# A change to a kernel

A Trainium2 kernel in raw Bass. Each change is traced through the code before it is run; then its result is given, and at the end why.

## The inputs

From the reference program:

~~~python
kernel_name = 'mk_flamingo_gated_d1_seqx_r8_5c1ed3'
~~~

The reference program's inputs, by name, type and shape:

~~~text
x: float32 [32, 128, 128]
ctx_1024: float32 [32, 128, 128]
mask_BxSxS2_bk1: bool [32, 128, 128]
g_xattn: float32 [1]
g_ffn: float32 [1]
L0_xattn_Wq: float32 [128, 128]
L0_xattn_bq: float32 [128]
L0_xattn_Wk: float32 [128, 128]
L0_xattn_bk: float32 [128]
L0_xattn_Wv: float32 [128, 128]
L0_xattn_bv: float32 [128]
L0_xattn_Wo: float32 [128, 128]
L0_xattn_bo: float32 [128]
L0_ffn_Wg: float32 [128, 8]
L0_ffn_bg: float32 [8]
L0_ffn_Wt: float32 [128, 1]
L0_ffn_bt: float32 [1]
L0_ffn_W1: float32 [8, 128, 512]
L0_ffn_b1: float32 [8, 512]
L0_ffn_W2: float32 [8, 512, 128]
L0_ffn_b2: float32 [8, 128]
~~~

## The kernel

This version passes the check below. Parts that the changes do not touch are left out, as marked.

~~~python
from contextlib import ExitStack
import concourse.bass as bass
from concourse import mybir
F32 = mybir.dt.float32
F32R = mybir.dt.float32r
BF16 = mybir.dt.bfloat16
U8 = mybir.dt.uint8
I32 = mybir.dt.int32
ALU = mybir.AluOpType
ACT = mybir.ActivationFunctionType
AX = mybir.AxisListType
P = 128
B, S, D = 32, 128, 128
H, HD = 16, 8
E, FF = 8, 512
TOK = B * S
GB = 2
GT = GB * S
NG = B // GB
SLABS, ROWS = 4, 4
COMBOS = 4
FC = FF // P
CH = E * FC
BT = 512
NB = TOK // BT
TPB = BT // P
LAG = 4
HBUF = 8
NGATE = E + 1
EPS = 1e-5
SCALE = float(HD) ** -0.5
MASKED = -(2.0 ** 126)
MAX_THRESHOLD = 0.125
NW = 2 * E
BANKS = [["merged", "p23", "x2T", "gate"],
         ["p01", "p67", "heads"],
         ["inputs", "wo", "p45", "v"]]
OF_CUR = {"heads"}
OF_PRV = {"merged", "wo", "x2T", "gate"}
def bank_of(what):
    return [what in order for order in BANKS].index(True)
# ... lines 42 to 58 left out
def gated_block(nc, a):
# ... lines 60 to 62 left out
    with ctx:
        def sb(name, shape, dt, stack=ctx):
            return stack.enter_context(nc.sbuf_tensor(name, shape, dt))
        def sem(name):
            return ctx.enter_context(nc.semaphore(name))
        x_all = sb("x_all", [P, B, D], F32)
# ... lines 69 to 72 left out
        b1_sb = sb("b1_sb", [P, CH], F32)
        b2_sb = sb("b2_sb", [P, E], F32)
        ident = sb("ident_sb", [P, P], F32)
        ident_b = sb("ident_b", [P, P], BF16)
        gates = sb("gates", [P, 2], F32)
        tanh_g = sb("tanh_g", [P, 2], F32)
        def sa(name, shape, dt):
            return sb(name, shape, dt, phase_a)
# ... lines 81 to 125 left out
        rstd2 = sa("rstd2", [P, GB], F32)
        x2n = sa("x2n", [P, GB, D], F32)
        x2T = sa("x2T_sb", [P, GT], F32)
        w_raw = sa("w_raw", [P, 512], F32)
        logits = sa("logits", [P, B, NGATE], F32)
        g_max = sa("g_max", [P, B], F32)
        g_exp = sa("g_exp", [P, B, E], F32)
        g_sum = sa("g_sum", [P, B], F32)
        g_thr = sa("g_thr", [P, B], F32)
        w_parts = sa("w_parts", [P, B, 3 * E], BF16)
        phase_a.close()
        def sbb(name, shape, dt):
            return sb(name, shape, dt, phase_b)
        expert_wT = sbb("expert_wT", [P, TOK], BF16)
        sel_words = sbb("sel_words", [P, E * P // 4], I32)
        sel = sbb("sel_b", [P, E, P], BF16)
        h_sb = sbb("h_sb", [P, HBUF, BT], F32)
        h_high = sbb("h_high", [P, HBUF, BT], F32R)
        h_low = sbb("h_low", [P, HBUF, BT], F32R)
        w_row = sbb("w_row", [P, 2, BT], F32)
        weighted = sbb("weighted", [P, 2, BT], F32)
        yT = sbb("yT", [P, BT], F32)
        y_out = sbb("y_out", [P, TPB, D], F32)
        phase_b.close()
        psum_a = ExitStack()
        scores = psum_a.enter_context(nc.psum_tensor("scores", [P, 4, 512], F32))
        misc = psum_a.enter_context(nc.psum_tensor("misc", [P, 3, 512], F32))
        heads = psum_a.enter_context(nc.psum_tensor("heads", [P, GB, GT], F32))
        psum_a.close()
        psum_b = ExitStack()
        ps_h = psum_b.enter_context(nc.psum_tensor("ps_h", [P, 4, BT], F32))
        ps_w = psum_b.enter_context(nc.psum_tensor("ps_w", [P, BT], F32))
        ps_t = psum_b.enter_context(nc.psum_tensor("ps_t", [P, TPB, D], F32))
        ps_y = psum_b.enter_context(nc.psum_tensor("ps_y", [P, 2, BT], F32))
        psum_b.close()
        psum_g = ExitStack()
        ps_wT = psum_g.enter_context(nc.psum_tensor("ps_wT", [P, 4, 1024], BF16))
        psum_g.close()
        x_in = sem("x_in")
        x_rest_in = sem("x_rest_in")
        waited = sem("waited")
        wts_early_in = sem("wts_early_in")
        wts_in = sem("wts_in")
        ctx_in = sem("ctx_in")
        mask_in = sem("mask_in")
        w_in = sem("w_in")
        sel_in = sem("sel_in")
        const_pool = sem("const_pool")
        const_act = sem("const_act")
        bias_low_done = sem("bias_low_done")
        qk_w_done = sem("qk_w_done")
        ln1_stats = sem("ln1_stats")
        ln1_aggr = sem("ln1_aggr")
        ln1_pool = sem("ln1_pool")
        ln1_done = sem("ln1_done")
        pad_done = sem("pad_done")
# ... lines 182 to 211 left out
        x2high_done = sem("x2high_done")
        x2low_done = sem("x2low_done")
        masknxt_done = sem("masknxt_done")
        maskcur_done = sem("maskcur_done")
        wsplit_high = sem("wsplit_high")
        wsplit_done = sem("wsplit_done")
        g_dve = sem("g_dve")
        g_act = sem("g_act")
        g_full = sem("g_full")
        wT_zeroed = sem("wT_zeroed")
        g_copied = sem("g_copied")
        sel_done = sem("sel_done")
        h_full = sem("h_full")
        h_done = sem("h_done")
        high2_done = sem("high2_done")
        low2_done = sem("low2_done")
        w2_done = sem("w2_done")
        wrow_full = sem("wrow_full")
        wrow_done = sem("wrow_done")
        weighted_done = sem("weighted_done")
        added = sem("added")
        t_full = sem("t_full")
        t_read = sem("t_read")
        y_stored = sem("y_stored")
        block = ctx.enter_context(nc.Block())
        N_WTS_EARLY = 7 * 16
        N_WTS = 7 * 16
        def settle(eng):
            eng.sem_inc(waited, 1)
        def misc_wait_full(eng, what, it):
            k = bank_of(what)
            eng.wait_ge(misc_full[k], fills(what, it))
        def misc_wait_read(eng, what, it):
            k = bank_of(what)
            eng.wait_ge(misc_read[k], fills(what, it))
        def misc_wait_free(eng, what, it):
            k = bank_of(what)
            n = fills(what, it)
            if not (isinstance(n, int) and n == 1):
                eng.wait_ge(misc_read[k], n - 1)
        def last_heads(it):
            prv, cur, nxt = it
            if nxt is None and cur is None:
                return fills("heads", (NG - 2, NG - 1, None))
            return fills("p01" if nxt is not None else "heads", it) - 1
        def wait_count(eng, s, n):
            if not (isinstance(n, int) and n <= 0):
                eng.wait_ge(s, n)
        def fill_of(group, b, s):
            return group * (GB * SLABS // 2) + (b * (SLABS // 2) + s // 2 + 1)
        def loop(eng, body):
            body(None, None, 0)
            body(None, 0, 1)
            body(0, 1, 2)
            with eng.Fori(2, NG - 1) as cur:
                body(cur - 1, cur, cur + 1)
            body(NG - 2, NG - 1, None)
            body(NG - 1, None, None)
        def wait_spare_loads(eng):
            eng.wait_ge(ctx_in, 16 * (NG + 1))
            eng.wait_ge(mask_in, 16 * (NG + 1))
            eng.wait_ge(w_in, 16 * (NG + 1))
        def loop_b(eng, body):
            body(0)
            body(1)
            with eng.Fori(2, NB) as g:
                body(g)
        @block.sync
        def _(sp):
# ... lines 281 to 338 left out
                    sp.dma_start(k_cur[:].bitcast(F32), k_stack[:].bitcast(F32)).then_inc(kcur_in, 16)
                    for r in range(ROWS):
                        rows = slice(32 * r, 32 * r + 24)
                        sp.dma_start(q_masked[rows, :, r, :].bitcast(F32), q_stack[rows, :, :].bitcast(F32)).then_inc(qm_in, 16)
                    sp.wait_ge(maskcur_done, nxt + 1)
                    settle(sp)
                    sp.dma_start(mask_words[:], mask_v[at]).then_inc(mask_in, 16)
            loop(sp, body)
            out_v = a["out"].rearrange("(g t p) d -> g p t d", p=P, t=TPB)
            with sp.Fori(0, NB) as g:
                sp.wait_ge(t_read, g + 1)
                settle(sp)
                sp.dma_start(out_v[g], y_out[:]).then_inc(y_stored, 16)
            sp.wait_ge(y_stored, 16 * NB)
        @block.gpsimd
        def _(pool):
            nc.gpsimd.memset(power[:], -0.5).then_inc(const_pool, 1)
            nc.gpsimd.memset(v_pad[:], 0.0).then_inc(const_pool, 1)
            pool.wait_ge(const_pool, 2)
            vv = v_pad[:].rearrange("p b (hh o) c -> p (b hh) o c", o=2)
            nc.gpsimd.memset(vv[:, :, 0, 8:16], 1.0).then_inc(const_pool, 1)
            nc.gpsimd.memset(vv[:, :, 1, 24:32], 1.0).then_inc(const_pool, 1)
            nc.gpsimd.memset(k_masked[:].bitcast(F32), 0.0).then_inc(pad_done, 1)
            def first_norm(n, lo, hi):
                pool.wait_ge(ln1_aggr, hi)
                nc.gpsimd.tensor_scalar(rstd[:, lo:hi], mean_var[:, lo:hi, 1], EPS, 1.0, ALU.add, ALU.mult).then_inc(ln1_pool, 1)
                pool.wait_ge(ln1_pool, 4 * n + 1)
                nc.gpsimd.tensor_tensor(rstd[:, lo:hi], rstd[:, lo:hi], power[:, lo:hi], ALU.pow).then_inc(ln1_pool, 1)
                pool.wait_ge(ln1_pool, 4 * n + 2)
                nc.gpsimd.tensor_tensor(shift[:, lo:hi], mean_var[:, lo:hi, 0], rstd[:, lo:hi], ALU.mult).then_inc(ln1_pool, 1)
                pool.wait_ge(ln1_pool, 4 * n + 3)
                nc.gpsimd.tensor_scalar(shift[:, lo:hi], shift[:, lo:hi], -1.0, 0.0, ALU.mult, ALU.add).then_inc(ln1_pool, 1)
                pool.wait_ge(ln1_pool, 4 * n + 4)
            first_norm(0, 0, 2 * GB)
            for b in range(GB):
                nc.gpsimd.tensor_scalar(xn[:, b, :], x_all[:, b, :], rstd[:, b:b + 1], shift[:, b:b + 1],
                                        ALU.mult, ALU.add).then_inc(xn_done, 1)
            pool.wait_ge(wts_in, N_WTS)
            pool.wait_ge(qk_w_done, 1)
            nc.gpsimd.tensor_scalar(bo_row[:], bo_row[:], tanh_g[:, 0:1], 0.0, ALU.mult, ALU.add).then_inc(const_pool, 1)
            def body(prv, cur, nxt):
                if nxt is not None:
                    if cur is not None:
                        last = {None: (None, None, 0), 0: (None, 0, 1)}.get(prv if prv is None or isinstance(prv, int) else "x")
                        k = bank_of("inputs")
                        pool.wait_ge(misc_full[k], fills("inputs", last) if last else (cur - 1) * len(BANKS[k]) + fills("inputs", (0, 0, 0)))
                        settle(pool)
                        ts = bass.ds(cur * GB + GB, GB)
# ... lines 387 to 390 left out
                        nc.gpsimd.tensor_tensor(xn[:], xn[:], shift[:, ts].unsqueeze(2).to_broadcast([P, GB, D]),
                                                ALU.add).then_inc(xn_done, GB)
                if cur is not None:
                    if prv is not None:
                        misc_wait_read(pool, "wo", (prv, cur, nxt))
                        settle(pool)
                    nc.gpsimd.tensor_tensor(x_biased[:], x_all[:, bass.ds(cur * GB, GB), :],
                                            bo_row[:].unsqueeze(1).to_broadcast([P, GB, D]), ALU.add).then_inc(biased_done, 1)
                if prv is not None:
                    pool.wait_ge(var2_done, prv + 1)
                    settle(pool)
                    nc.gpsimd.tensor_tensor(rstd2[:], rstd2[:], power[:, 0:GB], ALU.pow).then_inc(rstd2_done, 1)
                if nxt is not None:
                    if cur is not None:
# ... lines 405 to 407 left out
                    settle(pool)
                    nc.gpsimd.tensor_copy(mask_nxt[:], mask_words[:].bitcast(U8)).then_inc(masknxt_done, 1)
                    pool.wait_ge(w_in, 16 * nxt + 16)
                    settle(pool)
                    nc.gpsimd.tensor_copy(w_high[:, bass.ds(nxt, 1), :], w_raw[:]).then_inc(wsplit_high, 1)
                    pool.wait_ge(wsplit_high, nxt + 1)
                    settle(pool)
                    nc.gpsimd.tensor_tensor(w_low[:, bass.ds(nxt, 1), :], w_raw[:],
                                            w_high[:, bass.ds(nxt, 1), :].bitcast(F32), ALU.subtract).then_inc(wsplit_done, 1)
                    if cur is not None:
                        pool.wait_ge(scoresT_full[1], fill_of(cur, GB - 1, SLABS - 1))
                        settle(pool)
                    nc.gpsimd.tensor_copy(mask_cur[:], mask_words[:].bitcast(U8)).then_inc(maskcur_done, 1)
                if cur is not None and prv is None:
                    first_norm(1, 2 * GB, B)
                if prv is not None:
                    pool.wait_ge(x2high_done, prv + 1)
                    settle(pool)
                    nc.gpsimd.tensor_tensor(x2_low[:, bass.ds(prv * GT, GT)], x2T[:],
                                            x2_high[:, bass.ds(prv * GT, GT)].bitcast(F32), ALU.subtract).then_inc(x2low_done, 1)
            pool.wait_ge(const_pool, 5)
            loop(pool, body)
            wait_spare_loads(pool)
            pool.wait_ge(x2high_done, NG)
            nc.gpsimd.memset(expert_wT[:], 0.0).then_inc(wT_zeroed, 1)
            nc.gpsimd.dma_start(sel_words[:], a["sel"]).then_inc(sel_in, 16)
            pool.wait_ge(sel_in, 16)
            nc.gpsimd.tensor_copy(sel[:].rearrange("p e m -> p (e m)"), sel_words[:].bitcast(U8)).then_inc(sel_done, 1)
            def body_b(g):
                for e in range(1, E):
                    pool.wait_ge(weighted_done, g * E + (e + 1))
                    if e > 1:
                        pool.wait_ge(added, g * (E - 1) + (e - 1))
                    nc.gpsimd.tensor_tensor(yT[:], yT[:], weighted[:, e % 2, :], ALU.add).then_inc(added, 1)
            loop_b(pool, body_b)
        @block.scalar
        def _(act):
            act.wait_ge(wts_early_in, N_WTS_EARLY)
            nc.scalar.activation(tanh_g[:], gates[:], ACT.Tanh).then_inc(qk_w_done, 1)
            nc.scalar.activation(wqk_high[:, SLABS * P:], wqk_raw[:, SLABS * P:], ACT.Copy).then_inc(qk_w_done, 1)
            nc.scalar.activation(wqk_high[:, 0:SLABS * P], wqk_raw[:, 0:SLABS * P], ACT.Copy).then_inc(qk_w_done, 1)
            nc.scalar.activation(wv_high[:], wv_raw, ACT.Copy).then_inc(qk_w_done, 1)
            nc.scalar.activation(ident_b[:], ident[:], ACT.Copy).then_inc(const_act, 1)
            nc.scalar.activation(masked_ident[:], ident[:], ACT.Copy, scale=MASKED).then_inc(const_act, 1)
            def exp_slab(cur, b, s):
                act.wait_ge(scoresT_full[s % 2], fill_of(cur, b, s))
                wait_count(act, pv_done[s // 2], cur * GB + b)
                nc.scalar.activation(probs[:, s // 2, (s % 2) * 4 * S:(s % 2 + 1) * 4 * S], scores[:, s % 2, :],
                                     ACT.Exp, scale=SCALE).then_inc(scoresT_read[s % 2], 1)
            def body(prv, cur, nxt):
                it = (prv, cur, nxt)
                def parts(i):
                    what = f"p{i}{i + 1}"
                    misc_wait_full(act, what, it)
                    if i >= SLABS:
                        misc_wait_read(act, f"p{i - 4}{i - 3}", it)
                    for k in range(2):
                        nc.scalar.activation(part[:, (i + k) % 4, :], misc[:, bank_of(what), k * GT:(k + 1) * GT], ACT.Identity,
                                             scale=low_rows[:, i + k:i + k + 1],
                                             bias=bqk_low[:, i + k:i + k + 1]).then_inc(part_done, 1)
                if nxt is not None:
                    misc_wait_full(act, "inputs", it)
                    nc.scalar.activation(inT_high[:], misc[:, bank_of("inputs"), :], ACT.Copy).then_inc(high_done, 1)
                if prv is not None:
                    misc_wait_full(act, "merged", it)
                    nc.scalar.activation(mergedT[:], misc[:, bank_of("merged"), 0:GT], ACT.Copy).then_inc(misc_read[0], 1)
                if nxt is not None:
                    if cur is None:
                        act.wait_ge(bias_low_done, 1)
                    parts(0)
                if cur is not None:
                    act.wait_ge(max_full, cur + 1)
                    wait_count(act, max_in, cur * 16)
                    nc.scalar.activation(maxT[:], heads[0:2 * H, 0, :], ACT.Copy).then_inc(maxT_done, 1)
                if nxt is not None:
                    parts(2)
# ... lines 484 to 490 left out
                if prv is not None:
                    misc_wait_full(act, "x2T", it)
                    wait_count(act, x2low_done, prv)
                    nc.scalar.activation(x2T[:], misc[:, bank_of("x2T"), 0:GT], ACT.Copy).then_inc(misc_read[0], 1)
                if prv is not None:
                    misc_wait_read(act, "x2T", it)
                    nc.scalar.activation(x2_high[:, bass.ds(prv * GT, GT)], x2T[:], ACT.Copy).then_inc(x2high_done, 1)
                if cur is not None:
                    act.wait_ge(pv_done[1], cur * GB + GB)
                    nc.scalar.activation(headsT[:], heads[:], ACT.Copy).then_inc(headsT_done, 1)
            loop(act, body)
            act.wait_ge(g_dve, 2)
            nc.scalar.activation(g_exp[:], g_exp[:], ACT.Exp).then_inc(g_act, 1)
            nc.scalar.activation(g_thr[:], logits[:, :, E], ACT.Exp, scale=-1.0).then_inc(g_act, 1)
            act.wait_ge(wT_zeroed, 1)
            for q in range(4):
                act.wait_ge(g_full, q + 1)
                nc.scalar.activation(expert_wT[0:3 * E, 1024 * q:1024 * (q + 1)], ps_wT[0:3 * E, q, :], ACT.Copy).then_inc(g_copied, 1)
            wait_spare_loads(act)
            act.wait_ge(wts_in, N_WTS)
            def body_b(g):
                for j in range(CH):
                    e = j // FC
                    act.wait_ge(h_full, g * CH + (j + 1))
                    wait_count(act, low2_done, g * CH + (j - HBUF + 1))
                    nc.scalar.activation(h_sb[:, j % HBUF, :], ps_h[:, j % 4, :], ACT.Gelu_apprx_tanh,
                                         bias=b1_sb[:, j:j + 1]).then_inc(h_done, 1)
                    if j % FC == 2:
                        act.wait_ge(wrow_full, g * E + (e + 1))
                        wait_count(act, weighted_done, g * E + (e - 1))
                        nc.scalar.activation(w_row[:, e % 2, :], ps_w[:], ACT.Copy).then_inc(wrow_done, 1)
            loop_b(act, body_b)
        @block.vector
        def _(dve):
            def ln1(lo, hi):
                for t in range(lo, hi):
                    nc.vector.bn_stats(stats[:, t, :], x_all[:, t, :]).then_inc(ln1_stats, 1)
                for t in range(lo, hi):
                    dve.wait_ge(ln1_stats, t + 1)
                    nc.vector.bn_aggr(mean_var[:, t, :], stats[:, t, :]).then_inc(ln1_aggr, 1)
# ... lines 531 to 535 left out
            dve.wait_ge(qk_w_done, 4)
            nc.vector.tensor_tensor(wqk_low[:], wqk_raw, wqk_high[:].bitcast(F32), ALU.subtract).then_inc(qk_w_done, 1)
            nc.vector.tensor_tensor(wv_low[:], wv_raw, wv_high[:].bitcast(F32), ALU.subtract).then_inc(qk_w_done, 1)
            def max_slab(group, b, s):
                dve.wait_ge(scoresN_full[s % 2], fill_of(group, b, s))
                nc.vector.tensor_reduce(neg_max[:, b, ROWS * s:ROWS * s + ROWS],
                                        scores[:, 2 + s % 2, :].rearrange("p (r k) -> p r k", k=S),
                                        AX.X, ALU.max, negate=True).then_inc(scoresN_read[s % 2], 1)
            def body(prv, cur, nxt):
                it = (prv, cur, nxt)
                def stacks(i):
                    k = bank_of(f"p{i}{i + 1}")
                    dve.wait_ge(part_done, nxt * (2 * SLABS) + (i + 2))
                    for j in (i, i + 1):
                        dst = (k_stack if j < SLABS else q_stack)[:, j % SLABS, :]
                        ins = nc.vector.scalar_tensor_tensor(dst, misc[:, k, (j - i) * GT:(j - i + 1) * GT], bqk[:, j:j + 1],
                                                             part[:, j % 4, :].bitcast(F32), ALU.add, ALU.subtract)
                    ins.then_inc(misc_read[k], 1)
                if nxt is not None:
                    dve.wait_ge(high_done, nxt + 1)
                    nc.vector.tensor_tensor(inT_low[:], misc[:, bank_of("inputs"), :], inT_high[:].bitcast(F32),
                                            ALU.subtract).then_inc(misc_read[2], 1)
                if cur is not None:
                    max_slab(cur, 1, 2)
# ... lines 560 to 628 left out
            def second_norm_var(prv):
                for b in range(GB):
                    dve.wait_ge(stats2_done, prv * GB + (b + 1))
                    settle(dve)
                    nc.vector.bn_aggr(mean_var2[:, b, :], stats2[:, b, :]).then_inc(aggr2_done, 1)
                dve.wait_ge(aggr2_done, prv * GB + GB)
                nc.vector.tensor_scalar(rstd2[:], mean_var2[:, :, 1], EPS, None, ALU.add).then_inc(var2_done, 1)
            loop(dve, body)
            steps = [0]
            def step(ins):
                steps[0] += 1
                ins.then_inc(g_dve, 1)
                dve.wait_ge(g_dve, steps[0])
            wide = [P, B, E]
            V = nc.vector
# ... lines 644 to 651 left out
            step(V.reciprocal(g_thr[:], g_thr[:]))
            step(V.tensor_tensor(g_exp[:], g_exp[:], g_thr[:].unsqueeze(2).to_broadcast(wide), ALU.subtract))
            step(V.tensor_scalar(g_exp[:], g_exp[:], 0.0, None, ALU.max))
            step(V.tensor_reduce(g_sum[:], g_exp[:], AX.X, ALU.add))
            step(V.tensor_scalar(g_max[:], g_sum[:], 0.0, None, ALU.is_equal))
            step(V.tensor_tensor(g_sum[:], g_sum[:], g_max[:], ALU.add))
            step(V.reciprocal(g_sum[:], g_sum[:]))
            step(V.tensor_scalar(g_sum[:], g_sum[:], tanh_g[:, 1:2], None, ALU.mult))
            step(V.tensor_tensor(g_exp[:], g_exp[:], g_sum[:].unsqueeze(2).to_broadcast(wide), ALU.mult))
            for j in range(3):
                step(V.tensor_copy(w_parts[:, :, E * j:E * (j + 1)], g_exp[:]))
                if j < 2:
                    step(V.tensor_tensor(g_exp[:], g_exp[:], w_parts[:, :, E * j:E * (j + 1)], ALU.subtract))
            wait_spare_loads(dve)
            def finish(g):
                dve.wait_ge(t_full, g + 1)
                wait_count(dve, y_stored, g * 16)
                V.tensor_tensor(y_out[:], ps_t[:], x_all[:, bass.ds(g * TPB, TPB), :], ALU.add).then_inc(t_read, 1)
            def combine(g, e):
                dve.wait_ge(w2_done, g * CH + FC * (e + 1))
                dve.wait_ge(wrow_done, g * E + (e + 1))
                if e >= 2:
                    wait_count(dve, added, g * (E - 1) + (e - 2))
                elif e == 1:
                    wait_count(dve, added, g * (E - 1))
                else:
                    wait_count(dve, t_full, g)
                dst = yT[:] if e == 0 else weighted[:, e % 2, :]
                V.scalar_tensor_tensor(dst, ps_y[:, e % 2, :], b2_sb[:, e:e + 1], w_row[:, e % 2, :],
                                       ALU.add, ALU.mult).then_inc(weighted_done, 1)
            def body_b(g):
                def high(j):
                    dve.wait_ge(h_done, g * CH + (j + 1))
                    wait_count(dve, w2_done, g * CH + (j - HBUF + 1))
                    V.tensor_copy(h_high[:, j % HBUF, :], h_sb[:, j % HBUF, :]).then_inc(high2_done, 1)
                def low(j):
                    dve.wait_ge(high2_done, g * CH + (j + 1))
                    V.tensor_tensor(h_low[:, j % HBUF, :], h_sb[:, j % HBUF, :], h_high[:, j % HBUF, :].bitcast(F32),
                                    ALU.subtract).then_inc(low2_done, 1)
                high(0)
                for j in range(CH):
                    if j + 1 < CH:
                        high(j + 1)
                    low(j)
                    if j == 2 and not (isinstance(g, int) and g == 0):
                        finish(g - 1)
                    if j >= FC + LAG and j % FC == 0:
                        combine(g, (j - LAG) // FC - 1)
                for e in range((CH - LAG) // FC - 1, E):
                    combine(g, e)
            loop_b(dve, body_b)
            finish(NB - 1)
        @block.tensor
        def _(pe):
            mm = nc.tensor.matmul
            def body(prv, cur, nxt):
                it = (prv, cur, nxt)
                def turn(what, src, n=GB):
                    k = bank_of(what)
                    misc_wait_free(pe, what, it)
                    for b in range(n):
                        ins = nc.tensor.transpose(misc[:, k, b * S:(b + 1) * S], src(b), ident[:])
                    ins.then_inc(misc_full[k], 1)
                def project(i):
                    what = f"p{i}{i + 1}"
# ... lines 717 to 720 left out
                    for j in (i, i + 1):
# ... lines 722 to 726 left out
                        ins = mm(dst, wqk_low[:, cols], src_h, start=False, stop=True)
                    ins.then_inc(misc_full[k], 1)
                if nxt is not None:
                    pe.wait_ge(ctx_in, nxt * 16 + 16)
# ... lines 731 to 800 left out
                if nxt is not None:
                    misc_wait_free(pe, "v", it)
                    for b in range(GB):
# ... lines 804 to 807 left out
                        ins = mm(dst, h_, wv_low[:], start=False, stop=True)
                    ins.then_inc(misc_full[2], 1)
                if cur is not None:
                    values(cur, 1, 1)
# ... lines 812 to 814 left out
                if cur is not None:
                    misc_wait_free(pe, "heads", it)
                    pe.wait_ge(headsT_done, cur + 1)
                    for b in range(GB):
                        for k in range(2):
                            ins = nc.tensor.transpose(misc[:, bank_of("heads"), (2 * b + k) * P:(2 * b + k + 1) * P],
                                                      headsT[:, b, k * P:(k + 1) * P], ident[:])
                    ins.then_inc(misc_full[1], 1)
            def transposed(cur, b, s):
                wait_count(pe, scoresT_read[s % 2], fill_of(cur, b, s) - 1)
                dst = scores[:, s % 2, :].rearrange("p (r q) -> p r q", r=ROWS)
                mm(dst, k_cur[:, s, b * S:(b + 1) * S], q_masked[:, s, :, b * S:(b + 1) * S], start=True, stop=False)
                mm(dst, mask_cur[:, b, :], masked_ident[:].unsqueeze(1).to_broadcast([P, ROWS, P]),
                   start=False, stop=True).then_inc(scoresT_full[s % 2], 1)
            def natural(nxt, b, s):
                wait_count(pe, scoresN_read[s % 2], fill_of(nxt, b, s) - 1)
                dst = scores[:, 2 + s % 2, :].rearrange("p (r k) -> p r k", r=ROWS)
                mm(dst, q_stack[:, s, b * S:(b + 1) * S], k_masked[:, s, :, b * S:(b + 1) * S], start=True, stop=False)
                mm(dst, masked_ident[:], mask_nxt[:, b, :].unsqueeze(1).to_broadcast([P, ROWS, S]),
                   start=False, stop=True).then_inc(scoresN_full[s % 2], 1)
            def values(cur, b, k):
                for s in (2 * k, 2 * k + 1):
                    pe.wait_ge(scoresT_read[s % 2], fill_of(cur, b, s))
                if b == 0 and k == 0:
                    wait_count(pe, headsT_done, cur)
                for o in range(2):
                    for t in range(4):
                        hh = 2 * t + o
                        ins = mm(heads[32 * t:32 * t + 32, b, k * P:(k + 1) * P], v_pad[:, b, 8 * k + hh, :],
                                 probs[:, k, hh * S:(hh + 1) * S], start=(o == 0), stop=(o == 1))
                ins.then_inc(pv_done[k], 1)
            pe.wait_ge(wts_early_in, N_WTS_EARLY)
            pe.wait_ge(const_act, 2)
            loop(pe, body)
            pe.wait_ge(g_dve, 20)
            for q in range(4):
                for k in range(8):
                    ins = nc.tensor.transpose(ps_wT[0:3 * E, q, k * P:(k + 1) * P], w_parts[:, 8 * q + k, :], ident_b[:])
                ins.then_inc(g_full, 1)
            pe.wait_ge(g_copied, 4)
            pe.wait_ge(sel_done, 1)
            pe.wait_ge(wsplit_done, NW)
            pe.wait_ge(x2low_done, NG)
            pe.wait_ge(x2high_done, NG)
            def second(g, j):
                e, f = divmod(j, FC)
                if f == 0:
                    wait_count(pe, weighted_done, g * E + (e - 1) if e >= 2 else g * E)
                pe.wait_ge(high2_done, g * CH + (j + 1))
                pe.wait_ge(low2_done, g * CH + (j + 1))
                dst = ps_y[:, e % 2, :]
                cols = slice(f * P, (f + 1) * P)
                mm(dst, w_high[:, E + e, cols], h_high[:, j % HBUF, :], start=(f == 0), stop=False)
                mm(dst, w_high[:, E + e, cols], h_low[:, j % HBUF, :], start=False, stop=False)
                mm(dst, w_low[:, E + e, cols], h_high[:, j % HBUF, :], start=False, stop=(f == FC - 1)).then_inc(w2_done, 1)
            def untranspose(g):
                pe.wait_ge(added, (g + 1) * (E - 1))
                wait_count(pe, t_read, g)
                for t in range(TPB):
                    ins = nc.tensor.transpose(ps_t[:, t, :], yT[:, t * P:(t + 1) * P], ident[:])
                ins.then_inc(t_full, 1)
            def body_b(g):
                for j in range(CH):
                    e, f = divmod(j, FC)
                    wait_count(pe, h_done, g * CH + (j - 3) if j >= 4 else g * CH)
                    dst = ps_h[:, j % 4, :]
                    cols = slice(f * P, (f + 1) * P)
                    xh, xl = x2_high[:, bass.ds(g * BT, BT)], x2_low[:, bass.ds(g * BT, BT)]
                    mm(dst, w_high[:, e, cols], xh, start=True, stop=False)
                    mm(dst, w_high[:, e, cols], xl, start=False, stop=False)
                    mm(dst, w_low[:, e, cols], xh, start=False, stop=True).then_inc(h_full, 1)
                    if f == 1:
                        wait_count(pe, wrow_done, g * E + e)
                        mm(ps_w[:], sel[:, e, :], expert_wT[:, bass.ds(g * BT, BT)], start=True, stop=True).then_inc(wrow_full, 1)
                    if j == 2 and not (isinstance(g, int) and g == 0):
                        untranspose(g - 1)
                    if j >= LAG:
                        second(g, j - LAG)
                for j in range(CH - LAG, CH):
                    second(g, j)
            loop_b(pe, body_b)
            untranspose(NB - 1)
def kernel(**inputs):
# ... lines 898 to 901 left out
    def stack(w, axis_last):
        w = w.reshape(SLABS, ROWS, HD, axis_last)
        out = np.zeros((SLABS, ROWS, COMBOS, HD, axis_last), w.dtype)
        for c in range(3):
            out[:, :, c] = w
        return out.reshape(SLABS * P, axis_last)
    bq = stack(v["L0_xattn_bq"].reshape(D, 1), 1).reshape(SLABS, ROWS, COMBOS, HD)
    bk = stack(v["L0_xattn_bk"].reshape(D, 1), 1).reshape(SLABS, ROWS, COMBOS, HD)
    bk[:, 0, 3, 0:2] = 1.0
    low = np.zeros((2, SLABS, ROWS, COMBOS, HD), np.float32)
    low[0, :, :, 1] = 1.0
    low[1, :, :, 2] = 1.0
    sel = np.zeros((P, E, P), np.uint8)
    for e in range(E):
        for j in range(3):
            sel[E * j + e, e, :] = 1
    w2 = v["L0_ffn_W2"].reshape(E, FC, P, D).transpose(0, 2, 1, 3).reshape(E, P, FC * D)
    arrays = {
        "x": v["x"].reshape(TOK, D),
        "ctx": v["ctx_1024"].reshape(TOK, D),
        "mask": v["mask_BxSxS2_bk1"].view(np.int32),
        "wqk": np.concatenate([stack(v["L0_xattn_Wq"], D).T, stack(v["L0_xattn_Wk"], D).T], 1),
        "bqk": np.concatenate([bk.reshape(SLABS, P), bq.reshape(SLABS, P)], 0).T,
        "low_rows": low.reshape(2 * SLABS, P).T,
        "wvT": v["L0_xattn_Wv"].T,
        "woT": v["L0_xattn_Wo"].T,
        "bv": v["L0_xattn_bv"].reshape(1, D),
        "bo": v["L0_xattn_bo"].reshape(1, D),
        "g": np.concatenate([v["g_xattn"], v["g_ffn"]]).reshape(1, 2),
        "w_ffn": np.concatenate([v["L0_ffn_W1"], w2, w2[0:1]], 0),
        "b1": v["L0_ffn_b1"].reshape(CH, P).T,
        "b2": v["L0_ffn_b2"].T,
        "wg": np.concatenate([v["L0_ffn_Wg"], v["L0_ffn_Wt"]], 1),
        "bg": np.concatenate([v["L0_ffn_bg"], v["L0_ffn_bt"]]).reshape(1, NGATE),
        "ident": np.eye(P, dtype=np.float32),
        "sel": sel.reshape(P, E * P).view(np.int32),
    }
    arrays["ctx"] = np.concatenate([arrays["ctx"], arrays["ctx"][0:GT]], 0)
    arrays["mask"] = np.concatenate([arrays["mask"], arrays["mask"][0:GB]], 0)
    nc = bacc.Bacc("TRN2", target_bir_lowering=False, num_devices=1)
    feed, aps = {}, {}
    for name, arr in arrays.items():
        arr = np.ascontiguousarray(arr)
        feed[f"in_{name}"] = arr
        aps[name] = nc.dram_tensor(f"in_{name}", arr.shape, mybir.dt.from_np(arr.dtype), kind="ExternalInput").ap()
    aps["out"] = nc.dram_tensor("out_y", (TOK, D), F32, kind="ExternalOutput").ap()
# ... lines 948 to 951 left out
~~~

## The check

Each version is built for the chip and then run in the instruction-level simulator with its race detector on. The run must end, and the outputs must be finite and agree with the reference within bounds. A version can fail by a data race, a semaphore race, a deadlock, NaN or inf, wrong values, a read of memory that it has not written, or a refusal by the build. The simulator fills memory that was never written with NaN and refuses most reads of bytes that still belong to an earlier tile. The race detector takes semaphore waits and drains, with what follows from them, as order. Queue order serves between TensorE's matmuls and transposes, except in the row-tile case below; on another engine it does not order a compute instruction's write after an earlier compute instruction's read, whatever the distance. It also counts as data races, when nothing orders them, two engines on one PSUM bank and 32-partition quadrant, reads included; two matmuls from different row tiles of one tiling mode into one bank and quadrant; and two Pool instructions in which different Q7 cores both read or both write the same 16 partitions, the cores being counted from each operand's start partition. A wait on an engine's compute instruction covers its earlier compute instructions. Most reads of SBUF or PSUM bytes last written under another tensor's name are refused, padding included.

## Change 1, to the kernel above

~~~diff
--- before.py
+++ after.py
@@ -26,6 +26,7 @@
 TPB = BT // P
 LAG = 4
 HBUF = 8
+WBUF = 4
 NGATE = E + 1
 EPS = 1e-5
 SCALE = float(HD) ** -0.5
@@ -132,17 +133,14 @@
         g_exp = sa("g_exp", [P, B, E], F32)
         g_sum = sa("g_sum", [P, B], F32)
         g_thr = sa("g_thr", [P, B], F32)
-        w_parts = sa("w_parts", [P, B, 3 * E], BF16)
         phase_a.close()
         def sbb(name, shape, dt):
             return sb(name, shape, dt, phase_b)
-        expert_wT = sbb("expert_wT", [P, TOK], BF16)
-        sel_words = sbb("sel_words", [P, E * P // 4], I32)
-        sel = sbb("sel_b", [P, E, P], BF16)
+        expert_wT = sbb("expert_wT", [TPB * E, NB, P], F32)
         h_sb = sbb("h_sb", [P, HBUF, BT], F32)
         h_high = sbb("h_high", [P, HBUF, BT], F32R)
         h_low = sbb("h_low", [P, HBUF, BT], F32R)
-        w_row = sbb("w_row", [P, 2, BT], F32)
+        w_row = sbb("w_row", [P, WBUF, BT], F32)
         weighted = sbb("weighted", [P, 2, BT], F32)
         yT = sbb("yT", [P, BT], F32)
         y_out = sbb("y_out", [P, TPB, D], F32)
@@ -154,13 +152,10 @@
         psum_a.close()
         psum_b = ExitStack()
         ps_h = psum_b.enter_context(nc.psum_tensor("ps_h", [P, 4, BT], F32))
-        ps_w = psum_b.enter_context(nc.psum_tensor("ps_w", [P, BT], F32))
-        ps_t = psum_b.enter_context(nc.psum_tensor("ps_t", [P, TPB, D], F32))
+        ps_t = psum_b.enter_context(nc.psum_tensor("ps_t", [P, 2, TPB, D], F32))
         ps_y = psum_b.enter_context(nc.psum_tensor("ps_y", [P, 2, BT], F32))
         psum_b.close()
-        psum_g = ExitStack()
-        ps_wT = psum_g.enter_context(nc.psum_tensor("ps_wT", [P, 4, 1024], BF16))
-        psum_g.close()
+        w_dram = nc.dram_tensor("w_scratch", (E, NB, TPB, P), F32)
         x_in = sem("x_in")
         x_rest_in = sem("x_rest_in")
         waited = sem("waited")
@@ -169,7 +164,6 @@
         ctx_in = sem("ctx_in")
         mask_in = sem("mask_in")
         w_in = sem("w_in")
-        sel_in = sem("sel_in")
         const_pool = sem("const_pool")
         const_act = sem("const_act")
         bias_low_done = sem("bias_low_done")
@@ -218,16 +212,15 @@
         g_dve = sem("g_dve")
         g_act = sem("g_act")
         g_full = sem("g_full")
-        wT_zeroed = sem("wT_zeroed")
         g_copied = sem("g_copied")
-        sel_done = sem("sel_done")
+        w_stored = sem("w_stored")
         h_full = sem("h_full")
         h_done = sem("h_done")
-        high2_done = sem("high2_done")
+        high_even = sem("high_even")
+        high_odd = sem("high_odd")
         low2_done = sem("low2_done")
         w2_done = sem("w2_done")
-        wrow_full = sem("wrow_full")
-        wrow_done = sem("wrow_done")
+        wrow_in = [sem(f"wrow{i}_in") for i in range(WBUF)]
         weighted_done = sem("weighted_done")
         added = sem("added")
         t_full = sem("t_full")
@@ -345,10 +338,25 @@
                     sp.dma_start(mask_words[:], mask_v[at]).then_inc(mask_in, 16)
             loop(sp, body)
             out_v = a["out"].rearrange("(g t p) d -> g p t d", p=P, t=TPB)
-            with sp.Fori(0, NB) as g:
-                sp.wait_ge(t_read, g + 1)
-                settle(sp)
-                sp.dma_start(out_v[g], y_out[:]).then_inc(y_stored, 16)
+            sp.wait_ge(g_copied, 2)
+            settle(sp)
+            for t in range(TPB):
+                sp.dma_start(w_dram[:, :, t, :], expert_wT[t * E:(t + 1) * E, :, :]).then_inc(w_stored, 16)
+            sp.wait_ge(w_stored, 16 * TPB)
+            def body_b(g):
+                for e in range(E):
+                    wait_count(sp, weighted_done, g * E + (e - WBUF + 1))
+                    settle(sp)
+                    sp.dma_start(w_row[:, e % WBUF, :],
+                                 w_dram[e, bass.ds(g, 1), :, :].rearrange("g t p -> g (t p)").partition_broadcast(P)).then_inc(wrow_in[e % WBUF], 16)
+                    if e == WBUF and not (isinstance(g, int) and g == 0):
+                        sp.wait_ge(t_read, g)
+                        settle(sp)
+                        sp.dma_start(out_v[bass.ds(g - 1, 1)].rearrange("g p t d -> (g p) t d"), y_out[:]).then_inc(y_stored, 16)
+            loop_b(sp, body_b)
+            sp.wait_ge(t_read, NB)
+            settle(sp)
+            sp.dma_start(out_v[NB - 1], y_out[:]).then_inc(y_stored, 16)
             sp.wait_ge(y_stored, 16 * NB)
         @block.gpsimd
         def _(pool):
@@ -429,10 +437,6 @@
             loop(pool, body)
             wait_spare_loads(pool)
             pool.wait_ge(x2high_done, NG)
-            nc.gpsimd.memset(expert_wT[:], 0.0).then_inc(wT_zeroed, 1)
-            nc.gpsimd.dma_start(sel_words[:], a["sel"]).then_inc(sel_in, 16)
-            pool.wait_ge(sel_in, 16)
-            nc.gpsimd.tensor_copy(sel[:].rearrange("p e m -> p (e m)"), sel_words[:].bitcast(U8)).then_inc(sel_done, 1)
             def body_b(g):
                 for e in range(1, E):
                     pool.wait_ge(weighted_done, g * E + (e + 1))
@@ -502,23 +506,21 @@
             act.wait_ge(g_dve, 2)
             nc.scalar.activation(g_exp[:], g_exp[:], ACT.Exp).then_inc(g_act, 1)
             nc.scalar.activation(g_thr[:], logits[:, :, E], ACT.Exp, scale=-1.0).then_inc(g_act, 1)
-            act.wait_ge(wT_zeroed, 1)
-            for q in range(4):
+            for q in range(2):
                 act.wait_ge(g_full, q + 1)
-                nc.scalar.activation(expert_wT[0:3 * E, 1024 * q:1024 * (q + 1)], ps_wT[0:3 * E, q, :], ACT.Copy).then_inc(g_copied, 1)
+                nc.scalar.activation(expert_wT[:, 4 * q:4 * (q + 1), :], ps_t[0:TPB * E, q, :, :], ACT.Copy).then_inc(g_copied, 1)
             wait_spare_loads(act)
             act.wait_ge(wts_in, N_WTS)
             def body_b(g):
                 for j in range(CH):
-                    e = j // FC
                     act.wait_ge(h_full, g * CH + (j + 1))
                     wait_count(act, low2_done, g * CH + (j - HBUF + 1))
                     nc.scalar.activation(h_sb[:, j % HBUF, :], ps_h[:, j % 4, :], ACT.Gelu_apprx_tanh,
                                          bias=b1_sb[:, j:j + 1]).then_inc(h_done, 1)
-                    if j % FC == 2:
-                        act.wait_ge(wrow_full, g * E + (e + 1))
-                        wait_count(act, weighted_done, g * E + (e - 1))
-                        nc.scalar.activation(w_row[:, e % 2, :], ps_w[:], ACT.Copy).then_inc(wrow_done, 1)
+                    if j % 2 == 0:
+                        wait_count(act, w2_done, g * CH + (j - HBUF + 1))
+                        nc.scalar.activation(h_high[:, j % HBUF, :], ps_h[:, j % 4, :], ACT.Gelu_apprx_tanh,
+                                             bias=b1_sb[:, j:j + 1]).then_inc(high_even, 1)
             loop_b(act, body_b)
         @block.vector
         def _(dve):
@@ -658,18 +660,14 @@
             step(V.reciprocal(g_sum[:], g_sum[:]))
             step(V.tensor_scalar(g_sum[:], g_sum[:], tanh_g[:, 1:2], None, ALU.mult))
             step(V.tensor_tensor(g_exp[:], g_exp[:], g_sum[:].unsqueeze(2).to_broadcast(wide), ALU.mult))
-            for j in range(3):
-                step(V.tensor_copy(w_parts[:, :, E * j:E * (j + 1)], g_exp[:]))
-                if j < 2:
-                    step(V.tensor_tensor(g_exp[:], g_exp[:], w_parts[:, :, E * j:E * (j + 1)], ALU.subtract))
             wait_spare_loads(dve)
             def finish(g):
                 dve.wait_ge(t_full, g + 1)
                 wait_count(dve, y_stored, g * 16)
-                V.tensor_tensor(y_out[:], ps_t[:], x_all[:, bass.ds(g * TPB, TPB), :], ALU.add).then_inc(t_read, 1)
+                V.tensor_tensor(y_out[:], ps_t[:, 0, :, :], x_all[:, bass.ds(g * TPB, TPB), :], ALU.add).then_inc(t_read, 1)
             def combine(g, e):
                 dve.wait_ge(w2_done, g * CH + FC * (e + 1))
-                dve.wait_ge(wrow_done, g * E + (e + 1))
+                dve.wait_ge(wrow_in[e % WBUF], g * (E // WBUF * 16) + 16 * (e // WBUF + 1))
                 if e >= 2:
                     wait_count(dve, added, g * (E - 1) + (e - 2))
                 elif e == 1:
@@ -677,22 +675,21 @@
                 else:
                     wait_count(dve, t_full, g)
                 dst = yT[:] if e == 0 else weighted[:, e % 2, :]
-                V.scalar_tensor_tensor(dst, ps_y[:, e % 2, :], b2_sb[:, e:e + 1], w_row[:, e % 2, :],
+                V.scalar_tensor_tensor(dst, ps_y[:, e % 2, :], b2_sb[:, e:e + 1], w_row[:, e % WBUF, :],
                                        ALU.add, ALU.mult).then_inc(weighted_done, 1)
             def body_b(g):
                 def high(j):
                     dve.wait_ge(h_done, g * CH + (j + 1))
                     wait_count(dve, w2_done, g * CH + (j - HBUF + 1))
-                    V.tensor_copy(h_high[:, j % HBUF, :], h_sb[:, j % HBUF, :]).then_inc(high2_done, 1)
+                    V.tensor_copy(h_high[:, j % HBUF, :], h_sb[:, j % HBUF, :]).then_inc(high_odd, 1)
                 def low(j):
-                    dve.wait_ge(high2_done, g * CH + (j + 1))
+                    dve.wait_ge(high_odd if j % 2 else high_even, g * (CH // 2) + (j // 2 + 1))
                     V.tensor_tensor(h_low[:, j % HBUF, :], h_sb[:, j % HBUF, :], h_high[:, j % HBUF, :].bitcast(F32),
                                     ALU.subtract).then_inc(low2_done, 1)
-                high(0)
-                for j in range(CH):
-                    if j + 1 < CH:
-                        high(j + 1)
+                for j in range(0, CH, 2):
+                    high(j + 1)
                     low(j)
+                    low(j + 1)
                     if j == 2 and not (isinstance(g, int) and g == 0):
                         finish(g - 1)
                     if j >= FC + LAG and j % FC == 0:
@@ -846,13 +843,12 @@
             pe.wait_ge(wts_early_in, N_WTS_EARLY)
             pe.wait_ge(const_act, 2)
             loop(pe, body)
-            pe.wait_ge(g_dve, 20)
-            for q in range(4):
-                for k in range(8):
-                    ins = nc.tensor.transpose(ps_wT[0:3 * E, q, k * P:(k + 1) * P], w_parts[:, 8 * q + k, :], ident_b[:])
+            pe.wait_ge(g_dve, 15)
+            for q in range(2):
+                for k in range(4):
+                    tiles = g_exp[:, (4 * q + k) * TPB:(4 * q + k + 1) * TPB, :].rearrange("p t e -> p (t e)")
+                    ins = nc.tensor.transpose(ps_t[0:TPB * E, q, k, :], tiles, ident[:])
                 ins.then_inc(g_full, 1)
-            pe.wait_ge(g_copied, 4)
-            pe.wait_ge(sel_done, 1)
             pe.wait_ge(wsplit_done, NW)
             pe.wait_ge(x2low_done, NG)
             pe.wait_ge(x2high_done, NG)
@@ -860,7 +856,7 @@
                 e, f = divmod(j, FC)
                 if f == 0:
                     wait_count(pe, weighted_done, g * E + (e - 1) if e >= 2 else g * E)
-                pe.wait_ge(high2_done, g * CH + (j + 1))
+                pe.wait_ge(high_odd if j % 2 else high_even, g * (CH // 2) + (j // 2 + 1))
                 pe.wait_ge(low2_done, g * CH + (j + 1))
                 dst = ps_y[:, e % 2, :]
                 cols = slice(f * P, (f + 1) * P)
@@ -871,21 +867,20 @@
                 pe.wait_ge(added, (g + 1) * (E - 1))
                 wait_count(pe, t_read, g)
                 for t in range(TPB):
-                    ins = nc.tensor.transpose(ps_t[:, t, :], yT[:, t * P:(t + 1) * P], ident[:])
+                    ins = nc.tensor.transpose(ps_t[:, 0, t, :], yT[:, t * P:(t + 1) * P], ident[:])
                 ins.then_inc(t_full, 1)
             def body_b(g):
                 for j in range(CH):
                     e, f = divmod(j, FC)
                     wait_count(pe, h_done, g * CH + (j - 3) if j >= 4 else g * CH)
+                    if j % 2 == 0:
+                        wait_count(pe, high_even, g * (CH // 2) + (j - 4) // 2 + 1 if j >= 4 else g * (CH // 2))
                     dst = ps_h[:, j % 4, :]
                     cols = slice(f * P, (f + 1) * P)
                     xh, xl = x2_high[:, bass.ds(g * BT, BT)], x2_low[:, bass.ds(g * BT, BT)]
                     mm(dst, w_high[:, e, cols], xh, start=True, stop=False)
                     mm(dst, w_high[:, e, cols], xl, start=False, stop=False)
                     mm(dst, w_low[:, e, cols], xh, start=False, stop=True).then_inc(h_full, 1)
-                    if f == 1:
-                        wait_count(pe, wrow_done, g * E + e)
-                        mm(ps_w[:], sel[:, e, :], expert_wT[:, bass.ds(g * BT, BT)], start=True, stop=True).then_inc(wrow_full, 1)
                     if j == 2 and not (isinstance(g, int) and g == 0):
                         untranspose(g - 1)
                     if j >= LAG:
~~~

### Trace

1. Hunks in order.
- Constants: `WBUF = 4`.
- SBUF: `w_parts`, `sel_words` and `sel` go. `expert_wT` becomes `[32, 8, 128]` F32. `w_row` gets 4 slots.
- PSUM: `ps_w` and `ps_wT` go; `ps_t` becomes two banks. A DRAM tensor `w_scratch` appears.
- Semaphores: `sel_in`, `wT_zeroed`, `sel_done`, `high2_done`, `wrow_full` and `wrow_done` go. `w_stored`, `high_even`, `high_odd` and `wrow_in[0..3]` arrive.
- SP: four stores to `w_dram`, then eight row loads per block, with the output store at `e == WBUF`.
- Pool: the memset and selector work go.
- ACT: two copies out of `ps_t`; even `h_high` slots come from a second Gelu.
- DVE: the three splits go; `high` runs for odd j only; `combine` waits on `wrow_in`; `finish` reads `ps_t[:, 0]`.
- PE: 8 fp32 transposes; the waits on `g_copied` and `sel_done` go; a `high_even` wait is added; the selector matmul goes.

2. Gate count. The removed DVE loop had 3 copies and 2 subtracts, so 5 steps, and 20 − 5 = 15 matches `pe.wait_ge(g_dve, 15)`. The fifteenth step is the final write of `g_exp`, so its transposes read finished data.

3. Gate layout. For q=0,k=0 the input is `g_exp[:, 0:4, :]`, or `[128, 32]` with column t*8+e. The output is 32 partitions by 128 columns in `ps_t[0:32, 0, 0, :]`. For q=1,k=3 it is tiles 28..31. ACT copies q to `expert_wT[:, 4q:4q+4, :]`, so partition t*8+e, block 4q+k, column p. The store for t moves partitions 8t..8t+7, shape `[8, 8, 128]`, to `w_dram[:, :, t, :]` of the same shape. Four t values fill the scratch wholly. The read `w_dram[e, g, t, p]` flattens to t*128+p, the token order inside a block. Values agree.

4. Are DRAM reads ordered after writes? `sp.wait_ge(w_stored, 16 * TPB)` waits for 64, all four stores in full, which is the completion rule of the Trainium skill's DMA page. Closed.

5. PSUM. `ps_h` 0–3, `ps_t` 4–5, `ps_y` 6–7: eight banks. Banks 4 and 5 were `misc` 0 and 1. The gate work on DVE follows its reads there, and the exponentials that feed it follow ACT's whole loop. PE now writes `ps_h` without `g_copied`; banks 0–3 no longer hold the gate transposes. `untranspose(0)` overwrites bank 4, which ACT read: it waits `added` 7, which rests on `weighted_done`, `wrow_in`, then SP's `g_copied` 2. Ordered.

6. Second Gelu and `ps_h`. For j=4, PE waits `h_done` 1 and `high_even` 0//2+1 = 1, both readers of bank 0. For j=30, `high_even` 14 means index 26. For g=1, j=0 or 2, the wait is 16, the whole previous block. Odd banks have only the first Gelu. DVE never reads `ps_h`, so no two reading engines collide there.

7. Slots of `h_high`. ACT at j=8 waits `w2_done` 1, so `second(0)` is done; that waited `low2_done` 1, so DVE's read is finished too. DVE `high(9)` waits `w2_done` 2, and this also covers `low(8)` writing `h_low` slot 0, whose reader gave count 1. `h_sb` slot 0 is reused after `low2_done` 1. At g=1, j=0 the waits are 25, index 24, the same slot. The ready counts are 16 per block for each parity; j=0 even gives 1, j=1 odd gives 1, j=31 gives 16. Each semaphore has one incrementing engine.

8. Can the pairing lock up? DVE j=8: `high(9)` needs `h_done` 10, the PE matmul at 9, and `w2_done` 2, issued at PE 5. `combine(0)` needs `w2_done` 4, issued at PE 7. PE at 12 needs `weighted_done` 1 for `second(8)`; matmul 9 was issued before. At j=12, `combine(1)` needs `w2_done` 8, issued at PE 11, and PE 16 needs its result. At a boundary, PE issues `untranspose(g-1)` after matmul 2, resting only on `added` and `t_read`; DVE does `high(3)`, whose matmul follows, and then `finish`. No cycle.

9. Rows and stores. SP fills slots 0..3, and e=4 waits `weighted_done` 1, the reader of slot 0. At g=1,e=0 it waits 5, reader e=4. `combine` waits 16 then 32 in block 0, and 48 for g=1,e=0; only one load per slot is in flight, so counts cannot mix. The output store for g-1 waits `t_read` g, issued before `combine(g, 0)`. `finish(g-1)` wants `y_stored` 16(g-1), stores issued in earlier blocks. The last store follows `t_read` 8, total 128. No lock.

10. Phase b size: 4096 + 49152 + 8192 + 4096 + 2048 + 2048 = 69632 bytes, against 72704 before. No space trouble. Does it overwrite `g_exp` early? ACT's h writes follow `g_full` 2, and SP's rows follow `g_copied` 2. Should `expert_wT` overlap `g_exp`, q=0's write would precede transposes q=1; `g_exp` stands near the end of phase a, behind large buffers, so this is improbable.

11. Removed wait: `act.wait_ge(wT_zeroed, 1)` carried Pool's `wait_spare_loads`. Now ACT writes `expert_wT` before its own `wait_spare_loads(act)`, and SP loads `w_row` (offset 53248 to 61440 in the phase) with no wait for the spare loads at all. Same-queue DMAs are not ordered, says the Trainium skill's DMA page. So if the ctx or mask landing buffer lies in the first 4096 bytes, or in that range, there may be a race. The printed `w_raw` sits near the end of phase a, likely beyond 69632. Lines 81 to 125 are left out, so the other two places are undecided.

12. Pool's removed waits. PE still waits `wsplit_done`, `x2low_done` and `x2high_done` before block work, so DVE's first writes of `yT` and `weighted` stay ordered after Pool's last phase-a read through `w2_done`. `x2T`, read late by Pool, stands near the end, past `w_row`.

13. Operands. ACT reads PSUM and writes F32 or F32R SBUF; the transposes are fp32 in and out, with `ident`. The broadcast source is `[1, 512]` before `partition_broadcast(P)`; a possible extra dim of 1 resembles `w_high[:, bass.ds(nxt, 1), :]` against `w_raw[:]`. The `(g p)` merge has g of size 1. The builder's handling of these is not stated.

14. Weighing. Counts, layouts, banks and slots close. The riskiest new access is SP's `w_row` load beside the spare loads: the `g_copied` wait orders it after the gate work, yet nothing printed closes it against ctx and mask. Without a printed overlap the forecast leans to a pass, with a data race as the main alternative and a build refusal behind it.

Verdict before the run: it passes the check (chance of passing: 64 in 100).

### Result

The version passed the check. It also gave the right result on a Trainium2 chip.

## Why change 1 passed

A near version failed with a semaphore race:

~~~text
SemaphoreRace: DVE (I-1933) waits for semaphore $174 wrow_in >= 16, which can be met by SP (I-245) (incremented it to 16) and also by SP (I-251) (incremented it to 64): on hardware the wait may pass after either.
~~~

From that version to this one:

~~~diff
--- before.py
+++ after.py
@@ -221,5 +221,5 @@
         low2_done = sem("low2_done")
         w2_done = sem("w2_done")
-        wrow_in = sem("wrow_in")
+        wrow_in = [sem(f"wrow{i}_in") for i in range(WBUF)]
         weighted_done = sem("weighted_done")
         added = sem("added")
@@ -349,5 +349,5 @@
                     settle(sp)
                     sp.dma_start(w_row[:, e % WBUF, :],
-                                 w_dram[e, bass.ds(g, 1), :, :].rearrange("g t p -> g (t p)").partition_broadcast(P)).then_inc(wrow_in, 16)
+                                 w_dram[e, bass.ds(g, 1), :, :].rearrange("g t p -> g (t p)").partition_broadcast(P)).then_inc(wrow_in[e % WBUF], 16)
                     if e == WBUF and not (isinstance(g, int) and g == 0):
                         sp.wait_ge(t_read, g)
@@ -668,5 +668,5 @@
             def combine(g, e):
                 dve.wait_ge(w2_done, g * CH + FC * (e + 1))
-                dve.wait_ge(wrow_in, g * (E * 16) + 16 * (e + 1))
+                dve.wait_ge(wrow_in[e % WBUF], g * (E // WBUF * 16) + 16 * (e // WBUF + 1))
                 if e >= 2:
                     wait_count(dve, added, g * (E - 1) + (e - 2))
@@ -907,4 +907,8 @@
     low[0, :, :, 1] = 1.0
     low[1, :, :, 2] = 1.0
+    sel = np.zeros((P, E, P), np.uint8)
+    for e in range(E):
+        for j in range(3):
+            sel[E * j + e, e, :] = 1
     w2 = v["L0_ffn_W2"].reshape(E, FC, P, D).transpose(0, 2, 1, 3).reshape(E, P, FC * D)
     arrays = {
@@ -926,4 +930,5 @@
         "bg": np.concatenate([v["L0_ffn_bg"], v["L0_ffn_bt"]]).reshape(1, NGATE),
         "ident": np.eye(P, dtype=np.float32),
+        "sel": sel.reshape(P, E * P).view(np.int32),
     }
     arrays["ctx"] = np.concatenate([arrays["ctx"], arrays["ctx"][0:GT]], 0)
~~~

The easiest place to break is the row loads. In block 0, `wait_count(sp, weighted_done, g * E + (e - WBUF + 1))` gets -3, -2, -1 and 0 for `e` 0 to 3. None of these waits, so SP puts four broadcast loads in flight.

The near version counted all four on one `wrow_in`. Its first `combine` waited for 16, which the message says SP I-245 (to 16) or SP I-251 (to 64) can meet. The Trainium skill's page on DMA bandwidth and descriptors gives the chip's reason: a DMA's 16 increments come from engines that finish independently. Two DMAs in flight on one semaphore can therefore fill each other's count, so 16 would not prove that slot 0 had landed. It asks for one semaphore per in-flight slot.

Here `.then_inc(wrow_in[e % WBUF], 16)` gives each slot its own. The next load into slot 0, at `e` = 4, waits for `weighted_done` 1. Only `combine(0, 0)` can supply that, after its own wait for 16. The slot's second load raises the count from 16 to 32, and block 1 starts with a wait for 48. At every wait, one load alone can complete the count. The rule comes from the message and the skill page, and the simulator and chip passes agree with it.

The trace in hindsight. The forecast was right. Step 9 decided it: "only one load per slot is in flight, so counts cannot mix" is the property that the near version lacked, although the step did not spell out the failure of a shared semaphore. Steps 10 to 12 rested partly on left-out lines or placement guesses: where `g_exp`, `x2T` and the ctx and mask buffers lie. The pass shows that the checker found no race from that placement or from the removed `wT_zeroed` wait. It also settles step 13: the build accepts the broadcast source and the `(g p)` merge.

To carry over. When a change prefetches into a ring of DMA-filled slots, count the loads that may be in flight before the first consumer wait. Check that each semaphore has only one of them outstanding, or that each wait on it counts all that are outstanding, and that a slot's next load waits for a consumer that already waited for the previous one.
